# A change to a kernel

A Trainium2 kernel in Tile for eight cores. Each change is traced through the code before it is run; then its result is given, and at the end why.

## The inputs

From the reference program:

~~~python
kernel_name = 'mk_decoder_preln_d1_seqx_r4_672255'
~~~

The reference program's inputs, by name, type and shape, before any split over the cores:

~~~text
x: bfloat16 [32, 112, 256]
ctx_1024: bfloat16 [32, 375, 256]
L0_attn_W_qkv: bfloat16 [256, 768]
L0_attn_W_out: bfloat16 [256, 256]
L0_xattn_Wq: bfloat16 [256, 256]
L0_xattn_Wkv: bfloat16 [256, 512]
L0_xattn_Wo: bfloat16 [256, 256]
L0_xattn_rel_bias: bfloat16 [32, 16]
L0_ffn_router_w: bfloat16 [8, 256]
L0_ffn_gate_w: bfloat16 [8, 256, 512]
L0_ffn_gate_b: bfloat16 [8, 512]
L0_ffn_up_w: bfloat16 [8, 256, 512]
L0_ffn_up_b: bfloat16 [8, 512]
L0_ffn_down_w: bfloat16 [8, 512, 256]
L0_ffn_down_b: bfloat16 [8, 256]
~~~

## The kernel

This version passes the check below. Lines that stand in the diff are not repeated here, as marked.

~~~python
import numpy as np
# ... lines 2 to 8 stand in the diff
OP = mybir.AluOpType
AX = mybir.AxisListType
PSUM = bass.MemoryType.PSUM
B, S, D, KC, H = 4, 112, 256, 375, 16
T = B * S
CH = [(0, 128), (128, 128), (256, 119)]
RUNS = [[15, 0], [14, 21], [13, 48], [12, 66], [11, 80], [10, 89], [9, 96], [8, 100], [7, 104], [6, 105], [5, 106],
# ... lines 16 to 78 stand in the diff
        nc.sync.dma_start(out=gbr[:32, :], in_=ins["L0_ffn_gate_b"].rearrange("e (c p) -> (e c) p", p=128))
        nc.sync.dma_start(out=gbr[32:, :], in_=ins["L0_ffn_up_b"].rearrange("e (c p) -> (e c) p", p=128))
        db = per.tile([8, D], BF, name="db")
        nc.sync.dma_start(out=db[:], in_=ins["L0_ffn_down_b"][:, :])
        wg = per.tile([128, 8, 2, 512], BF, name="wg")
        wu = per.tile([128, 8, 2, 512], BF, name="wu")
        wd = per.tile([128, 8, 4, 256], BF, name="wd")
        for e in range(8):
            nc.sync.dma_start(out=wg[:, e], in_=ins["L0_ffn_gate_w"][e].rearrange("(k p) f -> p k f", p=128))
            nc.sync.dma_start(out=wu[:, e], in_=ins["L0_ffn_up_w"][e].rearrange("(k p) f -> p k f", p=128))
            nc.sync.dma_start(out=wd[:, e], in_=ins["L0_ffn_down_w"][e].rearrange("(k p) f -> p k f", p=128))
# ... lines 90 to 123 stand in the diff
            V.bn_stats(out=st[:], in_=src)
# ... lines 125 to 298 stand in the diff
                V.tensor_scalar(out=lgs[:], in0=lg[:], scalar1=m8[:, 0:1], scalar2=None, op0=OP.subtract)
                ex = wk.tile([S, 8], F32, name="ex")
                zs = wk.tile([S, 1], F32, name="zs")
                A.activation(out=ex[:], in_=lgs[:], func=AF.Exp, accum_out=zs[:])
                em = wk.tile([S, 8], F32, name="em")
                V.scalar_tensor_tensor(out=em[:], in0=lg[:], scalar=m8[:, 1:2], in1=ex[:], op0=OP.is_ge, op1=OP.mult)
                sm = wk.tile([S, 1], F32, name="sm")
                V.tensor_reduce(out=sm[:], in_=em[:], axis=AX.X, op=OP.add)
                V.scalar_tensor_tensor(out=sm[:], in0=zs[:], scalar=1e-9, in1=sm[:], op0=OP.mult, op1=OP.add)
                V.reciprocal(out=sm[:], in_=sm[:])
                V.tensor_scalar(out=gates[:, b], in0=em[:], scalar1=sm[:, 0:1], scalar2=None, op0=OP.mult)
# ... lines 310 to 350 stand in the diff
~~~

## The check

Each version is built for the chip and then run in the instruction-level simulator with its race detector on. The run must end, and the outputs must be finite and agree with the reference within bounds. A version can fail by a data race, a semaphore race, a deadlock, NaN or inf, wrong values, a read of memory that it has not written, or a refusal by the build. The simulator fills memory that was never written with NaN and refuses most reads of bytes that still belong to an earlier tile. Tile gives a tile its slot at its first write; tiles of one tag take their slots in the order in which the code first writes them, while other ready work may be reordered; a deadlock over slots is found when the kernel is built.

## Change 1, to the kernel above

~~~diff
--- before.py
+++ after.py
@@ -2,7 +2,6 @@
 import ml_dtypes
 import concourse.bass as bass
 from concourse import mybir
-from concourse.bass_isa import ReduceOp
 BF = mybir.dt.bfloat16
 F32 = mybir.dt.float32
 AF = mybir.ActivationFunctionType
@@ -16,63 +15,73 @@
         [4, 107], [3, 108], [2, 109], [1, 110], [0, 111], [17, 112], [18, 113], [19, 114], [20, 115], [21, 116],
         [22, 117], [23, 118], [24, 119], [25, 123], [26, 127], [27, 134], [28, 143], [29, 157], [30, 175], [31, 202]]
 NF = 512
-SAFE = False
+ORDER = [8 * g + 2 * r + p for r in range(4) for g in range(2) for p in range(2)]
 def input_shard_spec():
     sh = (("core_a", "core_b", "hbm"), None, None)
     return {"x": sh, "ctx_1024": sh}
+def _table(parts):
+    off, o = {}, 0
+    for n, a in parts.items():
+        off[n] = (o, a.shape[1])
+        o += a.shape[1]
+    return np.concatenate(list(parts.values()), 1).astype(ml_dtypes.bfloat16), off
 def _consts():
     c = {}
     c["ident"] = np.eye(128, dtype=np.float32)
     j = np.zeros((128, 112), np.float32)
     j[np.arange(112), 111 - np.arange(112)] = 1
     c["rev"] = j
+    pm = np.zeros((128, 512), np.float32)
+    col = np.arange(256)
+    pm[:, :256] = (col // 16) % 2 == 0
+    pm[:, 256:] = (col // 16) % 2 == 1
+    c["pm"] = pm
     k = np.arange(128)[:, None]
     q = np.arange(112)[None, :]
     c["cmask"] = ((k <= q) & (k > q - 64)).astype(np.float32)
-    hm = np.zeros((128, 4), np.float32)
-    hm[np.arange(128), (np.arange(128) % 64) // 16] = 1
-    c["hm"] = hm
-    oh = np.zeros((128, NF), np.float32)
+    d = {}
+    oh = np.zeros((32, NF), np.float32)
     for n, (bk, i0) in enumerate(RUNS):
         i1 = RUNS[n + 1][1] if n + 1 < len(RUNS) else NF
         oh[bk, i0:i1] = 1
-    c["oh"] = oh
-    sel = np.zeros((128, 8 * 128), np.float32)
+    d["oh"] = oh
+    sel = np.zeros((32, 8 * 128), np.float32)
     for e in range(8):
         sel[e, e * 128:(e + 1) * 128] = 1
-    c["sel"] = sel
-    off, o = {}, 0
-    for n, a in c.items():
-        off[n] = (o, a.shape[1])
-        o += a.shape[1]
-    return np.concatenate(list(c.values()), 1).astype(ml_dtypes.bfloat16), off
+    d["sel"] = sel
+    return _table(c), _table(d)
 def kernel(tc, ins, outs):
     nc = tc.nc
-    cb_np, off = _consts()
+    (cb_np, off), (db_np, off2) = _consts()
     cdram = nc.inline_tensor(cb_np, name="cbtab")
+    ddram = nc.inline_tensor(db_np, name="dbtab")
     fscr = nc.dram_tensor("fscr", [H, NF], BF)
     x, ctx = ins["x"], ins["ctx_1024"]
     V, A, G, PE = nc.vector, nc.scalar, nc.gpsimd, nc.tensor
     with tc.tile_pool(name="per", bufs=1) as per, tc.tile_pool(name="wk", bufs=2) as wk:
         x_sb = per.tile([S, B, D], BF, name="x_sb")
         nc.sync.dma_start(out=x_sb[:], in_=x.rearrange("b s d -> s b d"))
-        cb = per.tile([128, cb_np.shape[1]], BF, name="cb")
-        nc.scalar.dma_start(out=cb[:], in_=cdram[:, :])
-        wqkv = per.tile([128, 2, 768], BF, name="wqkv")
-        nc.sync.dma_start(out=wqkv[:], in_=ins["L0_attn_W_qkv"].rearrange("(k p) n -> p k n", p=128))
         relb = per.tile([32, H], BF, name="relb")
         nc.scalar.dma_start(out=relb[:], in_=ins["L0_xattn_rel_bias"][:, :])
+        cb2 = per.tile([32, db_np.shape[1]], BF, name="cb2")
+        nc.scalar.dma_start(out=cb2[:], in_=ddram[:, :])
+        cb = per.tile([128, cb_np.shape[1]], BF, name="cb")
+        nc.sync.dma_start(out=cb[:], in_=cdram[:, :])
+        wqkv = per.tile([128, 2, 768], BF, name="wqkv")
+        nc.scalar.dma_start(out=wqkv[:], in_=ins["L0_attn_W_qkv"].rearrange("(k p) n -> p k n", p=128))
+        A.preload_act_table_set("natural_log_exp_and_others")
         ctx_sb = per.tile([128, 12, D], BF, name="ctx_sb")
         cf = ctx.rearrange("b k d -> (b k) d")
-        nc.sync.dma_start(out=ctx_sb[:, 0:6, :], in_=cf[0:768, :].rearrange("(c p) d -> p c d", p=128))
-        nc.scalar.dma_start(out=ctx_sb[:, 6:11, :], in_=cf[768:1408, :].rearrange("(c p) d -> p c d", p=128))
-        nc.scalar.dma_start(out=ctx_sb[:92, 11, :], in_=cf[1408:1500, :])
+        nc.sync.dma_start(out=ctx_sb[:, 0:4, :], in_=cf[0:512, :].rearrange("(c p) d -> p c d", p=128))
         wkv = per.tile([128, 2, 512], BF, name="wkv")
         nc.sync.dma_start(out=wkv[:], in_=ins["L0_xattn_Wkv"].rearrange("(k p) n -> p k n", p=128))
         w256 = {}
-        for n in ["L0_attn_W_out", "L0_xattn_Wq", "L0_xattn_Wo"]:
+        for n in ["L0_xattn_Wq", "L0_attn_W_out", "L0_xattn_Wo"]:
             w256[n] = per.tile([128, 2, 256], BF, name=n)
             nc.sync.dma_start(out=w256[n][:], in_=ins[n].rearrange("(k p) n -> p k n", p=128))
+        nc.sync.dma_start(out=ctx_sb[:, 4:8, :], in_=cf[512:1024, :].rearrange("(c p) d -> p c d", p=128))
+        nc.sync.dma_start(out=ctx_sb[:, 8:11, :], in_=cf[1024:1408, :].rearrange("(c p) d -> p c d", p=128))
+        nc.sync.dma_start(out=ctx_sb[:92, 11, :], in_=cf[1408:1500, :])
         rw = per.tile([8, D], BF, name="rw")
         nc.sync.dma_start(out=rw[:], in_=ins["L0_ffn_router_w"][:, :])
         gbr = per.tile([64, 128], BF, name="gbr")
@@ -90,34 +99,43 @@
         def C(n, p=128):
             o, w = off[n]
             return cb[:p, o:o + w]
-        ident, rev = C("ident"), C("rev", 112)
+        def C2(n, p=32):
+            o, w = off2[n]
+            return cb2[:p, o:o + w]
+        ident, rev, cm0 = C("ident"), C("rev", 112), C("cmask", S)
         eps = per.tile([128, 1], F32, name="eps")
         V.memset(eps[:], 1e-5)
-        hmf = per.tile([128, 4], F32, name="hmf")
-        V.tensor_copy(out=hmf[:], in_=C("hm"))
         identf = per.tile([112, 112], F32, name="identf")
-        V.tensor_copy(out=identf[:], in_=ident[:112, :112])
         va = per.tile([S, B, H, 17], BF, name="va")
-        G.memset(va[:], 1.0)
         vx = per.tile([128, B, 3, H, 17], BF, name="vx")
-        G.memset(vx[:], 1.0)
         ctxT = per.tile([128, 2, 1536], BF, name="ctxT")
+        kxT = per.tile([128, 2, 1536], BF, name="kxT")
+        G.memset(va[:, :, :, 16:17], 1.0)
+        G.memset(vx[:, :, :, :, 16:17], 1.0)
         G.memset(ctxT[:, :, 1500:], 0.0)
-        kxT = per.tile([128, 2, 1536], BF, name="kxT")
-        G.memset(kxT[:, :, 1500:], 0.0)
+        NP = 5
+        Pbuf = [per.tile([128, H * S + 16], BF, name=f"P{i}") for i in range(NP)]
+        for p in Pbuf:
+            G.memset(p[:, H * S:], 0.0)
+        pcount = [0]
         EBm = per.tile([128, 3, H, S], BF, name="EBm")
         x2 = per.tile([S, B, D], F32, name="x2")
         x3 = per.tile([S, B, D], F32, name="x3")
-        qm = per.tile([128, 2, B, 4, S], BF, name="qm")
+        wqm = per.tile([128, 2, 2, 256], BF, name="wqm")
+        wxm = per.tile([128, 2, 2, 256], BF, name="wxm")
+        q2 = per.tile([128, 2, B, 2, S], BF, name="q2")
         kT = per.tile([128, 2, T], BF, name="kT")
+        xnT = per.tile([128, 2, T], BF, name="xnT")
         xn3T = per.tile([128, 2, T], BF, name="xn3T")
-        xn3Tf = per.tile([128, 2, T], F32, name="xn3Tf")
         rwT = per.tile([128, 2, 8], F32, name="rwT")
         gub = per.tile([128, 64], F32, name="gub")
         gates = per.tile([S, B, 8], F32, name="gates")
         gT = per.tile([8, T + 16], BF, name="gT")
         G.memset(gT[:, T:], 0.0)
-        def lnorm(src, dst, tagp):
+        for par in range(2):
+            for wm, src in ((wqm, wqkv[:, :, 0:256]),):
+                G.tensor_tensor(out=wm[:, par], in0=src, in1=C("pm")[:, 256 * par:256 * par + 256].unsqueeze(1).to_broadcast([128, 2, 256]), op=OP.mult)
+        def lnorm(src, dst, tagp, eng):
             st = wk.tile([S, 6], F32, name="st" + tagp)
             mv = wk.tile([S, 2], F32, name="mv" + tagp)
             rs = wk.tile([S, 1], F32, name="rs" + tagp)
@@ -125,174 +143,142 @@
             V.bn_aggr(out=mv[:], in_=st[:])
             A.activation(out=rs[:], in_=mv[:, 1:2], func=AF.Ln, bias=eps[:S, :], scale=1.0)
             A.activation(out=rs[:], in_=rs[:], func=AF.Exp, scale=-0.5)
-            V.tensor_scalar(out=dst, in0=src, scalar1=mv[:, 0:1], scalar2=rs[:, 0:1], op0=OP.subtract, op1=OP.mult)
+            eng.tensor_scalar(out=dst, in0=src, scalar1=mv[:, 0:1], scalar2=rs[:, 0:1], op0=OP.subtract, op1=OP.mult)
         with tc.tile_pool(name="pS", bufs=2, space=PSUM) as pS, tc.tile_pool(name="pM", bufs=2, space=PSUM) as pM, \
                 tc.tile_pool(name="pO", bufs=2, space=PSUM) as pO:
             def misc(shape, dt):
                 return pM.tile(shape, dt, name="misc")
             ft = misc([H, NF], F32)
-            PE.matmul(ft[:], lhsT=relb[:], rhs=C("oh", 32), start=True, stop=True)
+            PE.matmul(ft[:], lhsT=relb[:].rearrange("b (g r p) -> b r g p", g=2, r=4, p=2), rhs=C2("oh"), start=True, stop=True)
             fsb = per.tile([H, NF], BF, name="fsb")
-            if SAFE:
-                V.tensor_copy(out=fsb[:], in_=ft[:])
-            else:
-                A.activation(out=fsb[:], in_=ft[:], func=AF.Exp)
-            nc.sync.dma_start(out=fscr[:, :], in_=fsb[:])
+            A.activation(out=fsb[:], in_=ft[:], func=AF.Exp)
+            G.dma_start(out=fscr[:, :], in_=fsb[:])
             for c, (o, n) in enumerate(CH):
-                nc.sync.dma_start(out=EBm[:n, c], in_=bass.AP(tensor=fscr, offset=o, ap=[[1, n], [NF, H], [1, S]]))
-            tb = misc([128, 2, 8], BF)
-            for k in range(2):
-                PE.transpose(tb[:, k, :], rw[:, 128 * k:128 * k + 128], ident[:8, :8])
-            V.tensor_copy(out=rwT[:], in_=tb[:])
-            tb = misc([128, 64], BF)
-            PE.transpose(tb[:], gbr[:], ident[:64, :64])
-            V.tensor_copy(out=gub[:], in_=tb[:])
-            def transp(src, dst, perm, n=S):
+                G.dma_start(out=EBm[:n, c], in_=bass.AP(tensor=fscr, offset=o, ap=[[1, n], [NF, H], [1, S]]))
+            def transp(src, dst, perm):
                 tp = misc([128, 2, S], BF)
                 for k in range(2):
                     PE.transpose(tp[:, k, :], src[:, 128 * k:128 * k + 128], perm)
                 V.tensor_copy(out=dst, in_=tp[:])
-            xnT = per.tile([128, 2, T], BF, name="xnT")
             for b in range(B):
                 xn = wk.tile([S, D], BF, name="xn")
-                lnorm(x_sb[:, b], xn[:], "1")
+                lnorm(x_sb[:, b], xn[:], "1", V)
                 transp(xn, xnT[:, :, b * S:(b + 1) * S], ident[:S, :S])
             for g in range(2):
-                ps = misc([128, 512], F32)
-                for k in range(2):
-                    PE.matmul(ps[:, :T], lhsT=wqkv[:, k, 128 * g:128 * g + 128], rhs=xnT[:, k, :], start=k == 0, stop=k == 1)
-                for j in range(4):
-                    V.tensor_scalar(out=qm[:, g, :, j, :], in0=ps[:, :T].rearrange("p (b s) -> p b s", b=B),
-                                    scalar1=hmf[:, j:j + 1], scalar2=None, op0=OP.mult)
-                ps = misc([128, 512], F32)
-                for k in range(2):
-                    PE.matmul(ps[:, :T], lhsT=wqkv[:, k, 256 + 128 * g:384 + 128 * g], rhs=xnT[:, k, :], start=k == 0, stop=k == 1)
-                V.tensor_copy(out=kT[:, g, :], in_=ps[:, :T])
-            for b in range(B):
-                ps = misc([S, D], F32)
-                for k in range(2):
-                    PE.matmul(ps[:], lhsT=xnT[:, k, b * S:(b + 1) * S], rhs=wqkv[:, k, 512:], start=k == 0, stop=k == 1)
-                V.tensor_copy(out=va[:, b, :, 0:16], in_=ps[:].rearrange("p (h d) -> p h d", h=H))
-            for i in range(12):
-                n = 128 if i < 11 else 92
-                tp = misc([128, 2, 128], BF)
-                for k in range(2):
-                    PE.transpose(tp[:, k, :n], ctx_sb[:n, i, 128 * k:128 * k + 128], ident[:n, :n])
-                A.copy(out=ctxT[:, :, 128 * i:128 * i + n], in_=tp[:, :, :n])
-            for g in range(2):
-                for i in range(3):
+                for par in range(2):
                     ps = misc([128, 512], F32)
                     for k in range(2):
-                        PE.matmul(ps[:, :500], lhsT=wkv[:, k, 128 * g:128 * g + 128], rhs=ctxT[:, k, 500 * i:500 * i + 500],
-                                  start=k == 0, stop=k == 1)
-                    A.copy(out=kxT[:, g, 500 * i:500 * i + 500], in_=ps[:, :500])
-            for b in range(B):
-                for c, (o, n) in enumerate(CH):
-                    ps = misc([128, D], F32)
+                        PE.matmul(ps[:, :T], lhsT=wqm[:, par, k, 128 * g:128 * g + 128], rhs=xnT[:, k, :], start=k == 0, stop=k == 1)
+                    (A.copy if par else V.tensor_copy)(out=q2[:, g, :, par, :], in_=ps[:, :T].rearrange("p (b s) -> p b s", b=B))
+                ps = misc([128, 512], F32)
+                for k in range(2):
+                    PE.matmul(ps[:, :T], lhsT=wqkv[:, k, 256 + 128 * g:384 + 128 * g], rhs=xnT[:, k, :], start=k == 0, stop=k == 1)
+                (A.copy if g else V.tensor_copy)(out=kT[:, g, :], in_=ps[:, :T])
+            for bb in range(2):
+                ps = misc([S, 2, D], F32)
+                for i in range(2):
+                    b = 2 * bb + i
                     for k in range(2):
-                        PE.matmul(ps[:], lhsT=ctxT[:, k, b * KC + o:b * KC + o + 128], rhs=wkv[:, k, 256:],
-                                  start=k == 0, stop=k == 1)
-                    A.copy(out=vx[:, b, c, :, 0:16], in_=ps[:].rearrange("p (h d) -> p h d", h=H))
-            def attend(chunks, scale, add, mul, On):
+                        PE.matmul(ps[:, i], lhsT=xnT[:, k, b * S:(b + 1) * S], rhs=wqkv[:, k, 512:], start=k == 0, stop=k == 1)
+                (A.copy if bb else V.tensor_copy)(out=va[:, 2 * bb:2 * bb + 2, :, 0:16], in_=ps[:].rearrange("p i (h d) -> p i h d", h=H))
+            for par in range(2):
+                G.tensor_tensor(out=wxm[:, par], in0=w256["L0_xattn_Wq"][:], in1=C("pm")[:, 256 * par:256 * par + 256].unsqueeze(1).to_broadcast([128, 2, 256]), op=OP.mult)
+            def ctx_tr(i4):
+                tp = misc([128, 2, 4, 128], BF)
+                for j in range(4):
+                    i = 4 * i4 + j
+                    n = 128 if i < 11 else 92
+                    for k in range(2):
+                        PE.transpose(tp[:, k, j, :n], ctx_sb[:n, i, 128 * k:128 * k + 128], ident[:n, :n])
+                w = 512 if i4 < 2 else 476
+                A.copy(out=ctxT[:, :, 512 * i4:512 * i4 + w], in_=tp[:].rearrange("p k j s -> p k (j s)")[:, :, :w])
+            def ctx_k(i):
+                o = 512 * i
+                n = 512
+                for g in range(2):
+                    ps = misc([128, 512], F32)
+                    for k in range(2):
+                        PE.matmul(ps[:, :n], lhsT=wkv[:, k, 128 * g:128 * g + 128], rhs=ctxT[:, k, o:o + n], start=k == 0, stop=k == 1)
+                    (A.copy if g else V.tensor_copy)(out=kxT[:, g, o:o + n], in_=ps[:, :n])
+            def ctx_v(b):
+                for cs in ((0, 1), (2,)):
+                    ps = misc([128, 2, D], F32)
+                    for ii, c in enumerate(cs):
+                        o = CH[c][0]
+                        for k in range(2):
+                            PE.matmul(ps[:, ii], lhsT=ctxT[:, k, b * KC + o:b * KC + o + 128], rhs=wkv[:, k, 256:], start=k == 0, stop=k == 1)
+                    A.copy(out=vx[:, b, cs[0]:cs[-1] + 1, :, 0:16], in_=ps[:, :len(cs)].rearrange("p i (h d) -> p i h d", h=H))
+            def attend(chunks, scale, mul, On):
                 O = pO.tile([128, H, 17], F32, name="O")
-                Ps = []
-                if SAFE:
-                    mx = wk.tile([128, H * S], F32, name="mx", bufs=1)
-                    Ss = []
-                    for ci, (n, kt, qmk, vv) in enumerate(chunks):
-                        sf = wk.tile([128, H * S], F32, name=f"sf{ci}", bufs=1)
+                nch = len(chunks)
+                for ci, (n, kt, qmk, vv) in enumerate(chunks):
+                    P = Pbuf[pcount[0] % NP]
+                    pcount[0] += 1
+                    for t in range(2):
+                        Sp = pS.tile([128, 2, 512], F32, name="Sp")
                         for g in range(2):
-                            Sp = pS.tile([128, 2, 512], F32, name="Sp")
-                            for hf in range(2):
-                                PE.matmul(Sp[:n, hf, :448], lhsT=kt(g, hf), rhs=qmk(g, hf), start=True, stop=True)
-                            V.scalar_tensor_tensor(out=sf[:n, g * 896:(g + 1) * 896].rearrange("p (a c) -> p a c", a=2),
-                                                   in0=Sp[:n, :, :448], scalar=scale,
-                                                   in1=add(ci, n, g), op0=OP.mult, op1=OP.add)
-                        cm = wk.tile([128, H * S], F32, name="cm", bufs=1)
-                        G.partition_all_reduce(cm[:n, :], sf[:n, :], n, ReduceOp.max)
-                        if ci == 0:
-                            V.tensor_copy(out=mx[:n], in_=cm[:n])
-                        else:
-                            V.tensor_tensor(out=mx[:n], in0=mx[:n], in1=cm[:n], op=OP.max)
-                        Ss.append(sf)
-                for ci, (n, kt, qmk, vv) in enumerate(chunks):
-                    P = wk.tile([128, H * S + 16], BF, name="P", bufs=3)
-                    G.memset(P[:, H * S:], 0.0)
-                    if SAFE:
-                        V.tensor_tensor(out=Ss[ci][:n], in0=Ss[ci][:n], in1=mx[:n], op=OP.subtract)
-                        A.activation(out=P[:n, :H * S], in_=Ss[ci][:n], func=AF.Exp)
-                    else:
-                        for g in range(2):
-                            Sp = pS.tile([128, 2, 512], F32, name="Sp")
-                            for hf in range(2):
-                                PE.matmul(Sp[:n, hf, :448], lhsT=kt(g, hf), rhs=qmk(g, hf), start=True, stop=True)
-                            A.activation(out=P[:n, g * 896:(g + 1) * 896].rearrange("p (a c) -> p a c", a=2),
-                                         in_=Sp[:n, :, :448], func=AF.Exp, scale=scale)
-                        V.tensor_tensor(out=P[:n, :H * S].rearrange("p (h s) -> p h s", h=H),
-                                        in0=P[:n, :H * S].rearrange("p (h s) -> p h s", h=H), in1=mul(ci, n), op=OP.mult)
-                    Ps.append(P)
-                for h in range(H):
-                    for ci, (n, kt, qmk, vv) in enumerate(chunks):
-                        PE.matmul(O[:, h, :], lhsT=Ps[ci][:n, h * S:h * S + 128], rhs=vv(h), start=ci == 0, stop=ci == len(chunks) - 1)
+                            for rr in range(2):
+                                r = 2 * t + rr
+                                PE.matmul(Sp[:n, rr, 224 * g:224 * g + 224], lhsT=kt(g, r), rhs=qmk(g, r), start=True, stop=True)
+                        A.activation(out=P[:n, t * 896:(t + 1) * 896].rearrange("p (a c) -> p a c", a=2),
+                                     in_=Sp[:n, :, :448], func=AF.Exp, scale=scale)
+                    m, eng = mul(ci, n)
+                    eng.tensor_tensor(out=P[:n, :H * S].rearrange("p (h s) -> p h s", h=H),
+                                      in0=P[:n, :H * S].rearrange("p (h s) -> p h s", h=H), in1=m, op=OP.mult)
+                    for pos in range(H):
+                        h = ORDER[pos]
+                        PE.matmul(O[:, h, :], lhsT=P[:n, pos * S:pos * S + 128], rhs=vv(h), start=ci == 0 and pos == 0,
+                                  stop=ci == nch - 1, skip_group_check=True)
                 rc = wk.tile([S, H], F32, name="rc")
                 V.reciprocal(out=rc[:], in_=O[:S, :, 16])
                 V.tensor_tensor(out=On[:].rearrange("p (h d) -> p h d", h=H), in0=O[:S, :, 0:16],
                                 in1=rc[:].unsqueeze(2).to_broadcast([S, H, 16]), op=OP.mult)
-            cm0 = C("cmask", S)
-            if SAFE:
-                cadd = per.tile([S, S], F32, name="cadd")
-                V.tensor_scalar(out=cadd[:], in0=cm0, scalar1=1.0, scalar2=1e30, op0=OP.subtract, op1=OP.mult)
-                cadd8 = per.tile([S, 8, S], F32, name="cadd8")
-                for i in range(8):
-                    V.tensor_copy(out=cadd8[:, i, :], in_=cadd[:])
-            for b in range(B):
+            def outproj(On, perm, w, res, dst):
+                OT = wk.tile([128, 2, S], BF, name="OT")
+                transp(On, OT[:], perm)
+                ps = misc([S, D], F32)
+                for k in range(2):
+                    PE.matmul(ps[:], lhsT=OT[:, k, :], rhs=w256[w][:, k, :], start=k == 0, stop=k == 1)
+                V.tensor_tensor(out=dst, in0=ps[:], in1=res, op=OP.add)
+            def selfattn(b):
                 On = wk.tile([S, D], BF, name="On")
-                attend([(S, lambda g, hf: kT[64 * hf:64 * hf + 64, g, b * S:(b + 1) * S],
-                         lambda g, hf: qm[64 * hf:64 * hf + 64, g, b].rearrange("p j s -> p (j s)"),
+                attend([(S, lambda g, r: kT[32 * r:32 * r + 32, g, b * S:(b + 1) * S],
+                         lambda g, r: q2[32 * r:32 * r + 32, g, b].rearrange("p j s -> p (j s)"),
                          lambda h: va[:, b, h, :])], 0.25,
-                       lambda ci, n, g: cadd8[:].rearrange("p (a j) s -> p a (j s)", a=2),
-                       lambda ci, n: cm0.unsqueeze(1).to_broadcast([S, H, S]), On)
-                OT = wk.tile([128, 2, S], BF, name="OT")
-                transp(On, OT[:], ident[:S, :S])
-                ps = misc([S, D], F32)
-                for k in range(2):
-                    PE.matmul(ps[:], lhsT=OT[:, k, :], rhs=w256["L0_attn_W_out"][:, k, :], start=k == 0, stop=k == 1)
-                V.tensor_tensor(out=x2[:, b], in0=ps[:], in1=x_sb[:, b], op=OP.add)
+                       lambda ci, n: (cm0.unsqueeze(1).to_broadcast([S, H, S]), G if b else V), On)
+                outproj(On, ident[:S, :S], "L0_attn_W_out", x_sb[:, b], x2[:, b])
+            def xattn(b):
                 xn = wk.tile([S, D], BF, name="xn")
-                lnorm(x2[:, b], xn[:], "2")
+                lnorm(x2[:, b], xn[:], "2", V)
                 xnT2 = wk.tile([128, 2, S], BF, name="xnT2")
                 transp(xn, xnT2[:], rev)
-                qx = wk.tile([128, 2, 4, S], BF, name="qx")
+                qx = wk.tile([128, 2, 2, S], BF, name="qx")
+                ps = misc([128, 2, 2, S], F32)
                 for g in range(2):
-                    ps = misc([128, S], F32)
-                    for k in range(2):
-                        PE.matmul(ps[:], lhsT=w256["L0_xattn_Wq"][:, k, 128 * g:128 * g + 128], rhs=xnT2[:, k, :], start=k == 0, stop=k == 1)
-                    for j in range(4):
-                        V.tensor_scalar(out=qx[:, g, j, :], in0=ps[:], scalar1=hmf[:, j:j + 1], scalar2=None, op0=OP.mult)
+                    for par in range(2):
+                        for k in range(2):
+                            PE.matmul(ps[:, g, par], lhsT=wxm[:, par, k, 128 * g:128 * g + 128], rhs=xnT2[:, k, :], start=k == 0, stop=k == 1)
+                V.tensor_copy(out=qx[:], in_=ps[:])
                 On = wk.tile([S, D], BF, name="On")
                 def mk(ci, o, n):
-                    return (n, lambda g, hf: kxT[64 * hf:64 * hf + 64, g, b * KC + o:b * KC + o + n],
-                            lambda g, hf: qx[64 * hf:64 * hf + 64, g].rearrange("p j s -> p (j s)"),
+                    return (n, lambda g, r: kxT[32 * r:32 * r + 32, g, b * KC + o:b * KC + o + n],
+                            lambda g, r: qx[32 * r:32 * r + 32, g].rearrange("p j s -> p (j s)"),
                             lambda h: vx[:n, b, ci, h, :])
                 attend([mk(ci, o, n) for ci, (o, n) in enumerate(CH)], 1.0,
-                       lambda ci, n, g: EBm[:n, ci, 8 * g:8 * g + 8, :].rearrange("p (a j) s -> p a (j s)", a=2),
-                       lambda ci, n: EBm[:n, ci], On)
-                OT = wk.tile([128, 2, S], BF, name="OT")
-                transp(On, OT[:], rev)
-                ps = misc([S, D], F32)
-                for k in range(2):
-                    PE.matmul(ps[:], lhsT=OT[:, k, :], rhs=w256["L0_xattn_Wo"][:, k, :], start=k == 0, stop=k == 1)
-                V.tensor_tensor(out=x3[:, b], in0=ps[:], in1=x2[:, b], op=OP.add)
+                       lambda ci, n: (EBm[:n, ci], V), On)
+                outproj(On, rev, "L0_xattn_Wo", x2[:, b], x3[:, b])
+            def route(b):
                 xf = wk.tile([S, D], F32, name="xf")
-                lnorm(x3[:, b], xf[:], "3")
+                lnorm(x3[:, b], xf[:], "3", G)
                 tp = misc([128, 2, S], F32)
                 for k in range(2):
                     PE.transpose(tp[:, k, :], xf[:, 128 * k:128 * k + 128], identf[:])
-                V.tensor_copy(out=xn3T[:, :, b * S:(b + 1) * S], in_=tp[:])
-                V.tensor_copy(out=xn3Tf[:, :, b * S:(b + 1) * S], in_=tp[:])
+                xfT = wk.tile([128, 2, S], F32, name="xfT")
+                V.tensor_copy(out=xfT[:], in_=tp[:])
+                G.tensor_copy(out=xn3T[:, :, b * S:(b + 1) * S], in_=xfT[:])
                 lg = misc([S, 8], F32)
                 for k in range(2):
-                    PE.matmul(lg[:], lhsT=xn3Tf[:, k, b * S:(b + 1) * S], rhs=rwT[:, k, :], start=k == 0, stop=k == 1)
+                    PE.matmul(lg[:], lhsT=xfT[:, k, :], rhs=rwT[:, k, :], start=k == 0, stop=k == 1)
                 m8 = wk.tile([S, 8], F32, name="m8")
                 V.max(out=m8[:], in_=lg[:])
                 lgs = wk.tile([S, 8], F32, name="lgs")
@@ -310,41 +296,75 @@
                 gp = misc([8, S], F32)
                 PE.transpose(gp[:], gates[:, b], identf[:])
                 V.tensor_copy(out=gT[:, b * S:(b + 1) * S], in_=gp[:])
-        y_sb = per.tile([S, B, D], BF, name="y_sb")
+            def prep():
+                V.tensor_copy(out=identf[:], in_=ident[:112, :112])
+                tb = misc([128, 2, 8], BF)
+                for k in range(2):
+                    PE.transpose(tb[:, k, :], rw[:, 128 * k:128 * k + 128], ident[:8, :8])
+                V.tensor_copy(out=rwT[:], in_=tb[:])
+                tb = misc([128, 64], BF)
+                PE.transpose(tb[:], gbr[:], ident[:64, :64])
+                V.tensor_copy(out=gub[:], in_=tb[:])
+            selfattn(0)
+            ctx_tr(0)
+            ctx_k(0)
+            ctx_v(0)
+            selfattn(1)
+            xattn(0)
+            ctx_tr(1)
+            ctx_k(1)
+            ctx_v(1)
+            selfattn(2)
+            xattn(1)
+            prep()
+            route(0)
+            ctx_tr(2)
+            ctx_k(2)
+            ctx_v(2)
+            selfattn(3)
+            xattn(2)
+            route(1)
+            ctx_v(3)
+            xattn(3)
+            route(2)
+            route(3)
         with tc.tile_pool(name="pY", bufs=1, space=PSUM) as pY, tc.tile_pool(name="pG", bufs=2, space=PSUM) as pG:
-            Y = pY.tile([128, 4, D], F32, name="Y")
-            for b in range(B):
-                PE.matmul(Y[:, b, :], lhsT=gT[:, b * S:b * S + 128], rhs=db[:], start=b % 2 == 0, stop=False, skip_group_check=True)
+            o = outs[0].rearrange("(r b) s d -> s r b d", r=8)
+            pbs = per.tile([128, 8, T], BF, name="pbs")
             for e in range(8):
                 pb = pG.tile([128, 512], F32, name="pb")
-                PE.matmul(pb[:, :T], lhsT=C("sel", 8)[:, e * 128:(e + 1) * 128], rhs=gT[:, :T], start=True, stop=True)
-                pbs = wk.tile([128, T], BF, name="pbs")
-                V.tensor_copy(out=pbs[:], in_=pb[:, :T])
-                h = wk.tile([128, 4, T + 16], BF, name="h")
-                sl = wk.tile([128, 4, T], BF, name="sl")
-                G.memset(h[:, :, T:], 0.0)
-                for f in range(4):
-                    gp = pG.tile([128, 512], F32, name="gp")
-                    up = pG.tile([128, 512], F32, name="up")
-                    for k in range(2):
-                        PE.matmul(gp[:, :T], lhsT=wg[:, e, k, 128 * f:128 * f + 128], rhs=xn3T[:, k, :], start=k == 0, stop=k == 1)
-                    for k in range(2):
-                        PE.matmul(up[:, :T], lhsT=wu[:, e, k, 128 * f:128 * f + 128], rhs=xn3T[:, k, :], start=k == 0, stop=k == 1)
-                    A.activation(out=sl[:, f, :], in_=gp[:, :T], func=AF.Silu, bias=gub[:, 4 * e + f:4 * e + f + 1])
-                    V.tensor_tensor(out=sl[:, f, :], in0=sl[:, f, :], in1=pbs[:], op=OP.mult)
-                    V.scalar_tensor_tensor(out=h[:, f, :T], in0=up[:, :T], scalar=gub[:, 32 + 4 * e + f:33 + 4 * e + f],
-                                           in1=sl[:, f, :], op0=OP.add, op1=OP.mult)
-                for b in range(B):
+                PE.matmul(pb[:, :T], lhsT=C2("sel", 8)[:, e * 128:(e + 1) * 128], rhs=gT[:, :T], start=True, stop=True)
+                (A.copy if e % 2 else V.tensor_copy)(out=pbs[:, e], in_=pb[:, :T])
+            for (b0, nb) in ((0, 2), (2, 1), (3, 1)):
+                t0, n = b0 * S, nb * S
+                Y = pY.tile([128, nb, D], F32, name=f"Y{b0 % 2}")
+                for i in range(nb):
+                    PE.matmul(Y[:, i, :], lhsT=gT[:, (b0 + i) * S:(b0 + i) * S + 128], rhs=db[:], start=i == 0, stop=False, skip_group_check=True)
+                for e in range(8):
+                    h = wk.tile([128, 4, 224 + 16], BF, name="h", bufs=3)
+                    sl = wk.tile([128, 4, n], BF, name="sl")
+                    G.memset(h[:, :, n:n + 16], 0.0)
                     for f in range(4):
-                        PE.matmul(Y[:, b, :], lhsT=h[:, f, b * S:b * S + 128], rhs=wd[:, e, f, :], start=False,
-                                  stop=e == 7 and f == 3, skip_group_check=True)
-            for b in range(B):
-                V.tensor_tensor(out=y_sb[:, b], in0=Y[:S, b, :], in1=x3[:, b], op=OP.add)
-        every = per.tile([S, 8, B * D], BF, name="every")
-        with tc.collective(replica_groups=[list(range(8))], shared_outs=[every[:]], sems=1) as cc:
-            (recv,) = cc.sems
-            cc.remote_dma_broadcast_einops(every[:], y_sb[:].rearrange("p b d -> p (b d)"), remote_sem=recv, repeat="R p f -> S p R f")
-            cc.wait_inc(recv, 16, acquire=[every[:]])
-        o = outs[0].rearrange("(r b) s d -> s r b d", r=8)
-        for r in range(8):
-            (nc.sync if r % 2 else nc.scalar).dma_start(out=o[:, r], in_=every[:, r].rearrange("p (b d) -> p b d", b=B))
+                        gp = pG.tile([128, 512], F32, name="gp")
+                        up = pG.tile([128, 512], F32, name="up")
+                        for k in range(2):
+                            PE.matmul(gp[:, :n], lhsT=wg[:, e, k, 128 * f:128 * f + 128], rhs=xn3T[:, k, t0:t0 + n], start=k == 0, stop=k == 1)
+                        for k in range(2):
+                            PE.matmul(up[:, :n], lhsT=wu[:, e, k, 128 * f:128 * f + 128], rhs=xn3T[:, k, t0:t0 + n], start=k == 0, stop=k == 1)
+                        A.activation(out=sl[:, f, :], in_=gp[:, :n], func=AF.Silu, bias=gub[:, 4 * e + f:4 * e + f + 1])
+                        V.scalar_tensor_tensor(out=h[:, f, :n], in0=up[:, :n], scalar=gub[:, 32 + 4 * e + f:33 + 4 * e + f],
+                                               in1=sl[:, f, :], op0=OP.add, op1=OP.mult)
+                    V.tensor_tensor(out=h[:, :, :n], in0=h[:, :, :n], in1=pbs[:, e, t0:t0 + n].unsqueeze(1).to_broadcast([128, 4, n]), op=OP.mult)
+                    for i in range(nb):
+                        for f in range(4):
+                            PE.matmul(Y[:, i, :], lhsT=h[:, f, i * S:i * S + 128], rhs=wd[:, e, f, :], start=False,
+                                      stop=e == 7 and f == 3, skip_group_check=True)
+                y_sb = per.tile([S, nb, D], BF, name=f"y{b0}")
+                V.tensor_tensor(out=y_sb[:], in0=Y[:S], in1=x3[:, b0:b0 + nb], op=OP.add)
+                every = per.tile([S, 8, nb * D], BF, name=f"every{b0}")
+                with tc.collective(replica_groups=[list(range(8))], shared_outs=[every[:]], sems=1) as cc:
+                    (recv,) = cc.sems
+                    cc.remote_dma_broadcast_einops(every[:], y_sb[:].rearrange("p b d -> p (b d)"), remote_sem=recv, repeat="R p f -> S p R f")
+                    cc.wait_inc(recv, 16, acquire=[every[:]])
+                for q in range(4):
+                    nc.sync.dma_start(out=o[:, 2 * q:2 * q + 2, b0:b0 + nb, :], in_=every[:, 2 * q:2 * q + 2].rearrange("p r (b d) -> p r b d", b=nb))
~~~

### Trace

1. The diff in order.
 - Constants: `ORDER`, `_table`, a 128-row table `cb` (ident, rev, pm, cmask) and a 32-row table `cb2` (oh, sel).
 - Loads: queues change, and `ctx_sb` comes in four pieces.
 - Setup: ones only in column 16 of `va`/`vx`, five fixed `Pbuf` tiles, masked weights `wqm`/`wxm`, `q2`.
 - `lnorm` takes an engine; bias rows are permuted; `fscr` traffic moves to `G`.
 - Projections, `ctx_tr/ctx_k/ctx_v`, and `attend` in 32-row tiles with one `start` per O bank.
 - Phases are interleaved per batch; `prep` is deferred.
 - FFN in groups (0,2), (2,1), (3,1) with tags `Y0`, `Y1`; three collectives; 4-slice output DMAs.

2. Head order. `P` column is `t*896 + rr*448 + 224*g + 112*par`, so pos = 4r + 2g + par with r = 2t + rr. The features at rows 32r of group g hold heads 8g + 2r and 8g + 2r + 1; `pm` keeps `(col // 16) % 2 == par`. `ORDER` lists 8g+2r+p over r, g, p: pos 0 is head 0, pos 6 (r=1, g=1, p=0) is head 10, pos 15 is head 15. Bias: `relb` as "b r g p" puts the same order into `ft` rows, `fscr` and `EBm`. All four agree.

3. Do row tiles share a PSUM bank? `Sp[:n, rr, 224 * g:...]` is 2 banks per slot, 1792 bytes used in each. For t=0, bank 0 takes only r=0 and bank 1 only r=1; for t=1 another slot takes r=2 and r=3. Within a bank, g=0 and g=1 come from one row tile. The Trainium skill's PSUM page forbids different row tiles in one bank at once; none occur here. On slot reuse the `Exp` read lies between, and Tile waits on it. The second `start=True` clears bits only, and the finished columns keep their data.

4. Row start 96 for r=3, K=32: is the operand legal? The Trainium skill's TensorE page names tile positions 0/32/64/96, with lhsT and rhs starting together. `kT[32*r:...]` and `q2[32*r:...]` do, as do `kxT` and `qx`.

5. O accumulation. `O` is 16*17*4 = 1088 bytes, one bank. Each lhsT is 128 columns (pos 15: 1680 to 1808, the full width of `Pbuf`), so every matmul covers four quadrants. Only ci=0, pos=0 has `start`; it clears the bank. Positions 1 to 15 of ci=0 find clear bits and overwrite; ci=1 and 2 add. PE writes land in issue order. The last 16 columns were zeroed once for all partitions, and later writes stop at H*S. This closes.

6. Could `Pbuf` reuse race? Chunks take indices 0, 1, 2, ... mod 5 across 4 + 12 = 16 chunks. These are ordinary tiles, so the sixth chunk's `Exp` into P0 is ordered after the O matmuls of the first by Tile's WAR tracking. `m` on `G` or `V` touches SBUF only.

7. Reads of unwritten bytes. `va[..., 0:16]` is filled for bb=0,1, column 16 by memset. `vx` is filled for c=0,1 then 2 on all 128 partitions. `ctx_tr(0)`, `(1)`, `(2)` write 0–512, 512–1024, 1024–1500; `tp` at i4=2 is read only to 476 = 3*128 + 92. The memset covers 1500–1536.
 - `ctx_v(0)` reads to 384, `ctx_v(1)` to 759, `ctx_v(2)` to 1134, `ctx_v(3)` to 1509: each follows its transposes.
 - `xattn(0..2)` reads `kxT` to 375, 750 and 1125 after `ctx_k` wrote to 512, 1024 and 1536; `xattn(3)` reaches 1500.
 - `identf` and `rwT` are written in `prep()`, before `route(0)`; `gub` before the FFN; `wxm` before `xattn(0)`.
 No gap.

8. PSUM space. First phase: `pS` 2*2, `pM` 2, `pO` 2: 8 banks. The misc tiles peak at 2048 bytes (`[128,2,4,128]` BF, `[128,2,D]` F32). Second: `pb`, `gp`, `up` twice is 6, and `Y0`, `Y1` add 2: 8. It fits exactly.

9. SBUF. `per` sums near 171,000 bytes: expert weights 49,152, `Pbuf` 18,080, `every*` 16,384, `EBm` 10,752, `pbs` 7,168 among them. `wk` adds roughly 20,000. The limit is about 208 KiB = 212,992, so the margin exceeds 15 KiB.

10. DRAM scratch. `G.dma_start(out=fscr...)` and three reads at offsets 0, 128, 256. The last index is 256 + 118 + 111 = 485 < 512. The Trainium skill says one queue does not order dependent DMAs, so a Tile dependency on `fscr` must do it; both sides name the same tensor handle, and Tile tracks RAW by access history. Each read makes about 128*16 = 2048 runs, 32 KiB of write descriptors spread over 16 partitions' rings, small against 16 KiB per partition.

11. Engine legality. `G` reads x3, `xfT`, `P`, weights and tables, all SBUF. `V` ops take one PSUM input each: `ps` with `res`, `O` with `rc`, `up` with `sl`. PSUM writes come from PE alone. The 4-dim lhsT of `relb` has 16 columns in three free dims (steps 2, 8, 1), within the ISA's 4-D pattern.

12. FFN. `Y` for nb=2: i=0 clears the bank, i=1 overwrites on clear bits, then experts add. For b0=2, `Y0` is reused after `y0` has read it. `h` is 240 wide: nb=2 reads 112–240 with 224–240 zeroed; nb=1 reads 0–128 with 112–128 zeroed. `gT` for b=3 reads 336–464, its full width. The gate factor now multiplies `h` after `(up+bias)*silu`, the same product with another bf16 rounding.

13. Slot cycle? `lg` is dead before `gp` is needed; `transp` takes one misc tile and `outproj` another after it. `h` has three slots freed by Y matmuls that need only earlier work. No cycle appears.

14. Collectives. Each group has its own `y{b0}`, `every{b0}` and `cc.sems`, with `wait_inc(recv, 16, acquire=...)` before the output reads; every core runs the same order. The old count 16 covered one broadcast from each core, and each context still issues one. The semaphore allocation inside the collective is not printed.

15. Output DMA. For nb=2 the destination is s, r(2), b(2), d, steps 256, 114688, 28672, 1: r and b do not merge, so four dims face a source with contiguous rows of 1024. Earlier output DMAs had three. Is that refused? The Trainium skill does not state a dimension limit for plain DMA copies; shapes and elements match (112*2*2*256). This remains the doubtful operand, without a printed line against it.

16. Weighing: numbers, banks, slots and ordering close. The riskiest new access is the row-tiled write to `Sp`, closed by `Sp[:n, rr, ...]` giving each row tile its own bank. A build refusal of the four-dim store is the main remaining possibility. The forecast is a pass.

Verdict before the run: it passes the check (chance of passing: 69 in 100).

### Result

The version was refused by the build.

~~~text
AssertionError: matmul: the stationary operand (lhsT) lowers to [[16, 32], [2, 4], [8, 2], [1, 2]], which must be a [K, M] pattern with exactly one free dimension (got 4 dims including the partition dim); slice or rearrange lhsT so its free dims merge (the compiler back end: "RHS AP can only have one free dimension")
~~~

## Trying a fix

The build refuses the stationary operand of the first matmul, into `ft`. The change passes `relb[:].rearrange("b (g r p) -> b r g p", ...)`. The row pitch is 16 elements, so this lowers to 32 partitions at step 16, then r (step 2, count 4), g (step 8, count 2) and p (step 1, count 2). No neighbours merge: p covers 2 elements while g steps 8, and g covers 16 while r steps 2. Step 11 admitted the pattern by a 4-D limit, but a stationary operand may have one free dimension. The repair must keep the head order of `ORDER` and give the 16 columns in one free dimension. A VectorE copy into a second small tile does that once, before the matmul, and leaves `fscr` and `EBm` as they are. The other printed `lhsT` slices each have one contiguous free run, so none needs mending.

~~~diff
--- before.py
+++ after.py
@@ -150,5 +150,8 @@
                 return pM.tile(shape, dt, name="misc")
             ft = misc([H, NF], F32)
-            PE.matmul(ft[:], lhsT=relb[:].rearrange("b (g r p) -> b r g p", g=2, r=4, p=2), rhs=C2("oh"), start=True, stop=True)
+            relp = per.tile([32, H], BF, name="relp")
+            V.tensor_copy(out=relp[:].rearrange("b (r g p) -> b r g p", r=4, g=2, p=2),
+                          in_=relb[:].rearrange("b (g r p) -> b r g p", g=2, r=4, p=2))
+            PE.matmul(ft[:], lhsT=relp[:], rhs=C2("oh"), start=True, stop=True)
             fsb = per.tile([H, NF], BF, name="fsb")
             A.activation(out=fsb[:], in_=ft[:], func=AF.Exp)
~~~

`relp[:]` is one run of 16 columns, and the copy has the same 32 by 4 by 2 by 2 shape on both sides, with three free dimensions each. The tile costs 32 bytes per partition before padding, small beside the margin of step 9. The main risk is a fault hidden behind the first matmul: the four-dimensional output store of step 15, or the operands that start at partition 96. Neither is known to fail, so a pass is somewhat more likely. Chance of passing: 60 in 100.

The patched version was refused by the build.

~~~text
ValueError: Unable to balance aps with more than 3 dims for APs out and every0_1612 with shapes [112, 2, 2, 256] and [112, 4, 1, 256]; aps [[256, 112], [114688, 2], [28672, 2], [1, 256]] and [[4096, 112], [256, 4], [1, 1], [1, 256]]
Generated at kernel.py:373
ant_traceback:   File "test.py", line 546, in test_kernel
_ret = kernel(tc, ins, outs)
File "kernel.py", line 373, in kernel
nc.sync.dma_start(out=o[:, 2 * q:2 * q + 2, b0:b0 + nb, :], in_=every[:, 2 * q:2 * q + 2].rearrange("p r (b d) -> p r b d", b=nb))
I-1618:  SP DMACopy wait:S[DMAHW1_88]>=80 wait:S[DMAHOSTGEN1_88]>=16 wait:S[collective_0_88]>=16 out=[sym_ap(out)] in=[sym_ap(every0_1612)] queue=qSPDynamicHW mode=Copy oob_is_err=True cce_op=AluOpType.bypass single_packet=False ant_dge_precooked=False  update:S[DMAHW1_88]+=16 layer=timed_kernel
~~~

### A second try, on top of the first

The first fault is gone: the build now gets past the `ft` matmul to the output store, where another fault shows that the refusal had hidden. The message names `out` and `every0_1612`, so it is the group with b0=0 and nb=2. The `out` side has s (256, 112), r (114688, 2), b (28672, 2) and d (1, 256). Two b steps make 57344, not 114688, so r and b cannot merge, and four dimensions remain where a plain DMA may have three. The source could merge; `out` cannot. Step 15 named this store as the doubtful one. The change brought it by taking two ranks in each store. The repair has to fix either r or b per DMA. Fixing b keeps the two-rank slices and serves all three groups with one line.

~~~diff
--- before.py
+++ after.py
@@ -371,3 +371,4 @@
                     cc.wait_inc(recv, 16, acquire=[every[:]])
                 for q in range(4):
-                    nc.sync.dma_start(out=o[:, 2 * q:2 * q + 2, b0:b0 + nb, :], in_=every[:, 2 * q:2 * q + 2].rearrange("p r (b d) -> p r b d", b=nb))
+                    for i in range(nb):
+                        nc.sync.dma_start(out=o[:, 2 * q:2 * q + 2, b0 + i, :], in_=every[:, 2 * q:2 * q + 2, i * D:(i + 1) * D])
~~~

Both sides now have shape 112 by 2 by 256: `out` steps 256, 114688 and 1, the source 4096, 512 and 1 for nb=2. Together the stores still name each output row once, and each reads `every` after the acquired count. There are 16 stores in place of 12, which needs no new tile. What remains is a fault in the row tiles at partition 96, the three collectives or the numbers; the trace found none there. Chance of passing: 77 in 100.

The patched version passed the check.

The build accepts both patched places, and the whole version passes the check; it was not run on a chip. The patch cures both faults for the check: the permutation and every output row are kept. It adds one small copy and tile before the first matmul, and gives up the single store per rank pair in the b0=0 group. Fixing the rank and keeping b in one store, as before the change, would also do.

## Why change 1 failed

Two rules of the build decide the case, each stated by its message: a stationary operand has one free dimension, and both sides of a plain DMA must balance within three. Before the change `lhsT=relb[:]` was one run of 16 columns, and `o[:, r]` fixed the rank, which left only s, b and d in each store.

On a chip. The build refuses this version, so no program exists and nothing reaches a chip.

The trace in hindsight. Step 11 went wrong. It closed the operand with "within the ISA's 4-D pattern", a general operand layout, without checking the stationary operand's own rule. The steps it wrote, 2, 8 and 1, already show that the dims do not merge. Step 2 used the same rearrange for head order only.

Step 15 was right to doubt the output store, and the first try's run bore it out once the matmul no longer stopped the build. It had counted four dims, found that r and b do not merge and noted that earlier stores had three. It left the store standing for want of a printed limit, and step 16 still forecast a pass. A store that fixes b or r would have removed the doubt. In the patched version both are mended.

To carry over. When a change permutes a matmul's lhsT or widens a DMA slice, write out the [step, count] pairs of each side and merge what merges: an lhsT must come down to one free dim, and a plain DMA must balance within three dims. The general 4-D operand pattern settles neither.
